# A change to a kernel

A Trainium2 kernel in Tile. Each change is traced through the code before it is run; then its result is given, and at the end why.

## The inputs

From the reference program:

~~~python
kernel_name = 'mk_cond_resid_d1_seqx_r2_c37050'
_drawn_inputs = setup_inputs
def setup_inputs(seed: int=0):
    np.random.seed(seed)
    _w = jnp.asarray
    def _rec_inputs():
        import jax
        import jax.numpy as jnp
        _rk = jax.random.key(seed)
        x = 7.22e-05 + 1 * jax.random.normal(jax.random.fold_in(_rk, 1), (8, 512, 1024), jnp.float32)
        _lenS = 512 - jax.random.randint(jax.random.fold_in(_rk, 7), (8,), 0, max(1, 512 // 4) + 1, jnp.int32)
        _lenS2 = 512 - jax.random.randint(jax.random.fold_in(_rk, 8), (8,), 0, max(1, 512 // 4) + 1, jnp.int32)
        cond_2048 = jax.random.bernoulli(jax.random.fold_in(_rk, 11), 0.5063, (8, 1024)).astype(jnp.float32)
        return (x, cond_2048)
    x, cond_2048 = _rec_inputs()
    def _L0_cond_setup():
        import jax, jax.numpy as jnp
        import numpy as np
        NH = 8
        NEG = -1e+30
        key = jax.random.key(seed)
        k1, k2, k3, k4 = jax.random.split(key, 4)
        B, D, T = (4, 512, 1024)
        x = jax.random.normal(k1, (B, D, T), dtype=jnp.float32)
        mask = jax.random.randint(k2, (B, T), 0, 2).astype(jnp.float32)
        lim = float(np.sqrt(6.0 / (D + D)))
        Wq = jax.random.uniform(k3, (D, D), dtype=jnp.float32, minval=-lim, maxval=lim)
        Wo = jax.random.uniform(k4, (D, D), dtype=jnp.float32, minval=-lim, maxval=lim)
        return {'x': x, 'mask': mask, 'Wq': Wq, 'Wo': Wo}
    _L0_cond_all = _L0_cond_setup()
    _L0_cond_in = {k: v for k, v in _L0_cond_all.items() if k in ('Wq', 'Wo')}
    del _L0_cond_all
    return {'x': x, 'cond_2048': cond_2048, 'L0_cond_Wq': _L0_cond_in['Wq'], 'L0_cond_Wo': _L0_cond_in['Wo']}
def setup_inputs(seed=0):
    import zlib
    import numpy as np
    out = dict(_drawn_inputs(seed))
    spreads = {}
    factors = {}
    for name, (base, spread) in spreads.items():
        noise = np.random.default_rng([zlib.crc32(name.encode()), seed]).standard_normal(out[name].shape)
        drawn = base * np.exp(spread * noise) if base else spread * noise
        out[name] = jnp.asarray(drawn.astype(out[name].dtype))
    for name, factor in factors.items():
        out[name] = (out[name] * factor).astype(out[name].dtype)
    return out
~~~

## The kernel

This version passes the check below.

~~~python
import math
from collections import deque
from contextlib import ExitStack
import concourse.bass as bass
import concourse.tile as tile
from concourse import mybir
from concourse.masks import make_identity
from concourse._compat import with_exitstack
F32 = mybir.dt.float32
AF = mybir.ActivationFunctionType
ALU = mybir.AluOpType
PSUM = bass.MemoryType.PSUM
DRAM = bass.MemoryType.DRAM
NH = 8
NEG = -1e30
BIG = 3.0e38
Q = 32
@with_exitstack
def kernel_body(
    ctx: ExitStack,
    tc: tile.TileContext,
    x: bass.AP,
    mask: bass.AP,
    wq: bass.AP,
    wo: bass.AP,
    out: bass.AP,
):
    nc = tc.nc
    B, D, T = x.shape
    P = 128
    DK = D // NH
    SCALE = 1.0 / math.sqrt(DK)
    ND = D // P
    NT = T // P
    NB = 512
    NN = T // NB
    G = NB // P
    A = P // Q
    const = ctx.enter_context(tc.tile_pool(name="const", bufs=1))
    sb = ctx.enter_context(tc.tile_pool(name="sb", bufs=2))
    ps = ctx.enter_context(tc.tile_pool(name="ps", bufs=2, space=PSUM))
    dr = ctx.enter_context(tc.tile_pool(name="dr", bufs=2, space=DRAM))
    ident = const.tile([P, P], F32, name="ident")
    make_identity(nc, ident)
    wqT = const.tile([P, ND, D], F32, name="wqT")
    woT = const.tile([P, ND, D], F32, name="woT")
    def bank(name):
        return ps.tile([P, NB], F32, tag="t", name=name, bufs=4)
    xs, cqs, ncs, npens = {}, {}, {}, {}
    def load_batch(b):
        xs[b] = []
        for c in range(ND):
            xt = sb.tile([P, T], F32, tag="x", name=f"x_{b}_{c}", bufs=ND)
            nc.sync.dma_start(xt, x[b, c * P : (c + 1) * P, :])
            xs[b].append(xt)
    def load_mask(b):
        cq = sb.tile([P, NT], F32, tag="cq", name=f"cq_{b}")
        with nc.allow_non_contiguous_dma(reason="a column of the mask"):
            nc.sync.dma_start(cq, mask[b].rearrange("(t p) -> p t", p=P))
        n = sb.tile([P, NB], F32, tag="nc", name=f"nc_{b}")
        for r in range(2):
            nc.sync.dma_start(
                n[r * DK : (r + 1) * DK, :],
                mask[b, r * NB : (r + 1) * NB].partition_broadcast(DK),
            )
        nc.gpsimd.tensor_scalar(n, n, -SCALE, None, ALU.mult)
        npen = sb.tile([P, T], F32, tag="npen", name=f"npen_{b}")
        nc.sync.dma_start(npen, mask[b].partition_broadcast(P))
        nc.gpsimd.tensor_scalar(npen, npen, -1.0, NEG, ALU.add, ALU.mult)
        cqs[b], ncs[b], npens[b] = cq, n, npen
    def load_weights(w, nm):
        wn = sb.tile([P, ND, D], F32, tag="r", name=f"{nm}_n")
        nc.sync.dma_start(wn, w.rearrange("(c p) d -> p c d", p=P))
        return wn
    def turn_weights(wn, wT, nm):
        for dc in range(ND):
            pt = bank(f"{nm}_t{dc}")
            for ec in range(ND):
                nc.tensor.transpose(
                    pt[:, ec * P : (ec + 1) * P], wn[:, ec, dc * P : (dc + 1) * P], ident
                )
            if dc % 2:
                nc.scalar.copy(wT[:, dc, :], pt)
            else:
                nc.vector.tensor_copy(wT[:, dc, :], pt)
    q2s, k2s, v4s = {}, {}, {}
    def prep_tasks(b, pr):
        nm = f"{b}_{pr}"
        qT = sb.tile([P, T], F32, tag="qT", name=f"qT_{nm}", bufs=1)
        def project(n):
            cols = slice(n * NB, (n + 1) * NB)
            pq = bank(f"pq_{nm}_{n}")
            for dc in range(ND):
                nc.tensor.matmul(
                    pq,
                    wqT[:, dc, pr * P : (pr + 1) * P],
                    xs[b][dc][:, cols],
                    start=(dc == 0),
                    stop=(dc == ND - 1),
                )
            nc.scalar.copy(qT[:, cols], pq)
            if n < NN - 1:
                return
            for h in range(2):
                rows = slice(h * DK, (h + 1) * DK)
                q2 = sb.tile([P, T], F32, tag="q2", name=f"q2_{nm}_{h}", bufs=3)
                nc.sync.dma_start(q2[0:DK, :], qT[rows, :])
                nc.sync.dma_start(q2[DK:P, 0:NB], qT[rows, NB:T])
                nc.sync.dma_start(q2[DK:P, NB:T], qT[rows, 0:NB])
                k2 = sb.tile([P, NB], F32, tag="k2", name=f"k2_{nm}_{h}", bufs=3)
                nc.gpsimd.tensor_tensor(k2, q2[:, 0:NB], ncs[b], ALU.mult)
                q2s[b, pr, h], k2s[b, pr, h] = q2, k2
        def values():
            v = sb.tile([P, T], F32, tag="v", name=f"v_{nm}", bufs=1)
            nc.vector.transpose(
                v.rearrange("p (j b) -> p b j", j=Q), qT.rearrange("p (b j) -> p b j", j=Q)
            )
            vds[b, pr] = dr.tile([P, T], F32, tag="vd", name=f"vd_{nm}", bufs=3)
            nc.sync.dma_start(vds[b, pr], v)
        return [lambda n=n: project(n) for n in range(NN)] + [values]
    vds = {}
    def spread(b, pr, h):
        if (b, pr) not in vds:
            return
        v4 = sb.tile([P, DK, T // Q], F32, tag="v4", name=f"v4_{b}_{pr}_{h}", bufs=2)
        for a in range(A):
            nc.sync.dma_start(
                v4[a * Q : (a + 1) * Q, :, :].rearrange("i (d j) b -> i d (j b)", d=2),
                vds[b, pr][h * DK : (h + 1) * DK, :].rearrange("(d i) n -> i d n", i=Q),
            )
        v4s[b, pr, h] = v4
    es, rs, sums, ris, tes, rbs, cTs, avs = {}, {}, {}, {}, {}, {}, {}, {}
    def scores(u):
        b, pr, h, c = u
        nm = "%d_%d_%d_%d" % u
        q2, k2 = q2s[b, pr, h], k2s[b, pr, h]
        s = ps.tile([P, T], F32, tag="s", name=f"s_{nm}")
        for r in range(2):
            at = (c * P + r * NB) % T
            nc.tensor.matmul(
                s[:, r * NB : (r + 1) * NB],
                q2[r * DK : (r + 1) * DK, at : at + P],
                k2[r * DK : (r + 1) * DK, :],
                start=True,
                stop=True,
            )
        if c == 0:
            sums[b, pr, h] = sb.tile([P, NT], F32, tag="sum", name=f"sum_{nm}")
            rs[b, pr, h] = sb.tile([P, T // Q, NT, Q], F32, tag="r", name=f"r_{nm}")
        e = sb.tile([P, T], F32, tag="e", name=f"e_{nm}", bufs=4)
        least = sb.tile([P, 1], F32, tag="least", name=f"least_{nm}", bufs=4)
        nc.vector.tensor_tensor_reduce(
            e, s, npens[b], cqs[b][:, c : c + 1], BIG, ALU.add, ALU.min, least
        )
        nc.scalar.activation(
            e, e, AF.Exp, bias=least, scale=-1.0, accum_out=sums[b, pr, h][:, c : c + 1]
        )
        es[u] = e
    def turn(u):
        b, pr, h, c = u
        nc.vector.transpose(
            rs[b, pr, h][:, :, c, :], es.pop(u).rearrange("p (b j) -> p b j", j=Q)
        )
    def invert(head):
        ris[head] = sb.tile([P, NT], F32, tag="ri", name="ri_%d_%d_%d" % head)
        nc.vector.reciprocal(ris[head], sums.pop(head))
    def shares(head):
        b, pr, h = head
        nm = "%d_%d_%d" % head
        ri = ris.pop(head)
        pt = bank(f"pr_{nm}")
        nc.tensor.transpose(pt[:NT, :P], ri, ident)
        rt = sb.tile([NT, P], F32, tag="rt", name=f"rt_{nm}")
        nc.scalar.copy(rt, pt[:NT, :P])
        row = dr.tile([NT, P], F32, tag="row", name=f"row_{nm}")
        nc.sync.dma_start(row, rt)
        if h == 0:
            rbs[b, pr] = sb.tile([P, T], F32, tag="rb", name=f"rb_{nm}", bufs=1)
        nc.sync.dma_start(
            rbs[b, pr][h * DK : (h + 1) * DK, :],
            row.rearrange("t p -> (t p)").partition_broadcast(DK),
        )
    def attend(head, part):
        b, pr, h = head
        nm = "%d_%d_%d" % head
        v4, r = v4s[head], rs[head]
        if part == 0:
            avs[head] = [bank(f"av_{nm}_{a}") for a in range(A)]
        av = avs[head]
        for g in range(part * A // 2, (part + 1) * A // 2):
            for t in range(NT):
                m = t % 2
                for a in range(A):
                    nc.tensor.matmul(
                        av[a][m * DK : (m + 1) * DK, 0 : NT * Q],
                        v4[a * Q : (a + 1) * Q, :, A * t + g],
                        r[a * Q : (a + 1) * Q, A * t + g, :, :].rearrange("p c j -> p (c j)"),
                        start=(g == 0 and t < 2),
                        stop=(g == A - 1 and t >= NT - 2),
                    )
        if part == 0:
            return
        rows = slice(h * DK, (h + 1) * DK)
        if h == 0:
            tes[b, pr] = [
                sb.tile([P, NT, A, Q], F32, tag=f"te{m}", name=f"te{m}_{nm}", bufs=1)
                for m in range(2)
            ]
            cTs[b, pr] = [
                sb.tile([P, NB], F32, tag="cT", name=f"cT_{nm}_{n}", bufs=10) for n in range(NN)
            ]
        te = tes[b, pr]
        for a in range(A):
            for m in range(2):
                nc.scalar.copy(
                    te[m][rows, :, a, :],
                    av[a][m * DK : (m + 1) * DK, 0 : NT * Q].rearrange("p (c j) -> p c j", j=Q),
                )
        del avs[head], rs[head]
        flat = [te[m].rearrange("p c a j -> p (c a j)") for m in range(2)]
        for n in range(NN):
            cols = slice(n * NB, (n + 1) * NB)
            nc.gpsimd.tensor_tensor(
                flat[0][rows, cols], flat[0][rows, cols], flat[1][rows, cols], ALU.add
            )
            nc.gpsimd.tensor_tensor(
                cTs[b, pr][n][rows, :], flat[0][rows, cols], rbs[b, pr][rows, cols], ALU.mult
            )
        if h == 1 and pr == ND - 1:
            outs.extend(lambda ec=ec, n=n: output(b, ec, n) for n in range(NN) for ec in range(ND))
    def output(b, ec, n):
        nm = f"{b}_{ec}_{n}"
        cols = slice(n * NB, (n + 1) * NB)
        xr = sb.tile([P, NB], F32, tag="xr", name=f"xr_{nm}")
        nc.sync.dma_start(xr, x[b, ec * P : (ec + 1) * P, cols])
        po = bank(f"po_{nm}")
        for dc in range(ND):
            nc.tensor.matmul(
                po,
                woT[:, dc, ec * P : (ec + 1) * P],
                cTs[b, dc][n],
                start=(dc == 0),
                stop=(dc == ND - 1),
            )
        o = sb.tile([P, NB], F32, tag="o", name=f"o_{nm}")
        nc.scalar.copy(o, po)
        nc.gpsimd.tensor_tensor(o, o, xr, ALU.add)
        nc.gpsimd.dma_start(out[b, ec * P : (ec + 1) * P, cols], o)
    order = [(b, pr) for b in range(B) for pr in range(ND)]
    heads = [(b, pr, h) for b, pr in order for h in range(2)]
    preps, outs = deque(), deque()
    with tc.manual_schedule():
        wqn = load_weights(wq, "wq")
        load_batch(0)
        load_mask(0)
        won = load_weights(wo, "wo")
        turn_weights(wqn, wqT, "wq")
        for task in prep_tasks(*order[0]):
            task()
        for h in range(2):
            spread(*order[0], h)
        turn_weights(won, woT, "wo")
        last = None
        for i in range(len(heads) + 1):
            head = heads[i] if i < len(heads) else None
            before = heads[i - 1] if i else None
            if head:
                b, pr, h = head
                if h == 0:
                    nxt = order.index((b, pr)) + 1
                    if nxt < len(order):
                        preps.extend(prep_tasks(*order[nxt]))
                elif pr == ND - 2 and b + 1 < B:
                    load_batch(b + 1)
                    load_mask(b + 1)
            for s in range(NT // 2):
                for c in (2 * s, 2 * s + 1):
                    if head:
                        scores((*head, c))
                    if last:
                        turn(last)
                        if last[3] == NT - 1:
                            invert(last[:3])
                    last = (*head, c) if head else None
                if s in (1, 2) and before:
                    attend(before, s - 1)
                    if s == 2 and order.index(before[:2]) + 1 < len(order):
                        spread(*order[order.index(before[:2]) + 1], before[2])
                if s in (0, 3):
                    if preps:
                        preps.popleft()()
                    if outs and not (head and head[2] == 0):
                        outs.popleft()()
                if s == 0 and before:
                    shares(before)
        while outs:
            outs.popleft()()
_INS = ['x', 'cond_2048', 'L0_cond_Wq', 'L0_cond_Wo']
_OUTS = [((8, 512, 1024), 'float32')]
def kernel(**inputs):
    import numpy as _np
    import concourse.bacc as _bacc
    import concourse.tile as _tile
    from concourse import mybir as _mybir
    from concourse.bass_utils import run_bass_kernel_spmd as _run
    nc = _bacc.Bacc("TRN2", target_bir_lowering=False, num_devices=1)
    arrays, args = {}, []
    for name in _INS:
        a = _np.ascontiguousarray(inputs[name])
        arrays[f"in_{name}_dram"] = a
        args.append(nc.dram_tensor(f"in_{name}_dram", a.shape, _mybir.dt.from_np(a.dtype), kind="ExternalInput").ap())
    for i, (shape, dtype) in enumerate(_OUTS):
        dt = _mybir.dt.from_np(_np.dtype(dtype))
        args.append(nc.dram_tensor(f"out_{i}_dram", shape, dt, kind="ExternalOutput").ap())
    with _tile.TileContext(nc) as tc:
        kernel_body(tc, *args)
    r = _run(nc, [arrays], core_ids=[0])
    got = tuple(r.results[0][f"out_{i}_dram"] for i in range(len(_OUTS)))
    return got[0]
~~~

## The check

Each version is built for the chip and then run in the instruction-level simulator with its race detector on. The run must end, and the outputs must be finite and agree with the reference within bounds. A version can fail by a data race, a semaphore race, a deadlock, NaN or inf, wrong values, a read of memory that it has not written, or a refusal by the build. The simulator fills memory that was never written with NaN and refuses most reads of bytes that still belong to an earlier tile. Tile gives a tile its slot at its first write; tiles of one tag take their slots in the order in which the code first writes them, while other ready work may be reordered; a deadlock over slots is found when the kernel is built. The race detector takes semaphore waits and drains, with what follows from them, as order. Queue order serves between TensorE's matmuls and transposes, except in the row-tile case below; on another engine it does not order a compute instruction's write after an earlier compute instruction's read, whatever the distance. It also counts as data races, when nothing orders them, two engines on one PSUM bank and 32-partition quadrant, reads included; two matmuls from different row tiles of one tiling mode into one bank and quadrant; and two Pool instructions in which different Q7 cores both read or both write the same 16 partitions, the cores being counted from each operand's start partition. A wait on an engine's compute instruction covers its earlier compute instructions. Most reads of SBUF or PSUM bytes last written under another tensor's name are refused, padding included.

## Change 1, to the kernel above

~~~diff
--- before.py
+++ after.py
@@ -34,6 +34,8 @@
     NT = T // P
     NB = 512
     NN = T // NB
+    NF = D // DK
+    W = NB // 2
     G = NB // P
     A = P // Q
     const = ctx.enter_context(tc.tile_pool(name="const", bufs=1))
@@ -42,22 +44,29 @@
     dr = ctx.enter_context(tc.tile_pool(name="dr", bufs=2, space=DRAM))
     ident = const.tile([P, P], F32, name="ident")
     make_identity(nc, ident)
-    wqT = const.tile([P, ND, D], F32, name="wqT")
-    woT = const.tile([P, ND, D], F32, name="woT")
+    wqT = const.tile([P, NF, D], F32, name="wqT")
+    woT = const.tile([P, NF, D], F32, name="woT")
+    ris = [const.tile([P, Q], F32, name=f"ri_{i}") for i in range(2)]
+    for ri in ris:
+        nc.gpsimd.memset(ri, 1.0)
     def bank(name):
         return ps.tile([P, NB], F32, tag="t", name=name, bufs=4)
     xs, cqs, ncs, npens = {}, {}, {}, {}
     def load_batch(b):
         xs[b] = []
-        for c in range(ND):
-            xt = sb.tile([P, T], F32, tag="x", name=f"x_{b}_{c}", bufs=ND)
-            nc.sync.dma_start(xt, x[b, c * P : (c + 1) * P, :])
+        for c in range(NF):
+            xt = sb.tile([P, NB], F32, tag="x", name=f"x_{b}_{c}", bufs=NF)
+            for r in range(NN):
+                nc.sync.dma_start(
+                    xt[r * DK : (r + 1) * DK, :],
+                    x[b, c * DK : (c + 1) * DK, r * NB : (r + 1) * NB],
+                )
             xs[b].append(xt)
     def load_mask(b):
         cq = sb.tile([P, NT], F32, tag="cq", name=f"cq_{b}")
         with nc.allow_non_contiguous_dma(reason="a column of the mask"):
             nc.sync.dma_start(cq, mask[b].rearrange("(t p) -> p t", p=P))
-        n = sb.tile([P, NB], F32, tag="nc", name=f"nc_{b}")
+        n = sb.tile([P, NB], F32, tag="nc", name=f"nc_{b}", bufs=1)
         for r in range(2):
             nc.sync.dma_start(
                 n[r * DK : (r + 1) * DK, :],
@@ -79,37 +88,45 @@
                 nc.tensor.transpose(
                     pt[:, ec * P : (ec + 1) * P], wn[:, ec, dc * P : (dc + 1) * P], ident
                 )
-            if dc % 2:
-                nc.scalar.copy(wT[:, dc, :], pt)
-            else:
-                nc.vector.tensor_copy(wT[:, dc, :], pt)
-    q2s, k2s, v4s = {}, {}, {}
+            for h in range(2):
+                for r in range(2):
+                    dst = wT[r * DK : (r + 1) * DK, 2 * dc + h, :]
+                    src = pt[h * DK : (h + 1) * DK, :]
+                    if r:
+                        nc.scalar.copy(dst, src)
+                    else:
+                        nc.vector.tensor_copy(dst, src)
+    qds, q2s, k2s, v4s = {}, {}, {}, {}
+    def load_head(b, pr, h):
+        q2 = sb.tile([P, T], F32, tag="q2", name=f"q2_{b}_{pr}_{h}")
+        k2 = sb.tile([P, NB], F32, tag="k2", name=f"k2_{b}_{pr}_{h}")
+        qd = qds[b, pr][h * DK : (h + 1) * DK, :]
+        nc.sync.dma_start(q2[0:DK, :], qd)
+        nc.sync.dma_start(q2[DK:P, 0:NB], qd[:, NB:T])
+        nc.sync.dma_start(q2[DK:P, NB:T], qd[:, 0:NB])
+        nc.gpsimd.tensor_tensor(k2, q2[:, 0:NB], ncs[b], ALU.mult)
+        q2s[b, pr, h], k2s[b, pr, h] = q2, k2
     def prep_tasks(b, pr):
         nm = f"{b}_{pr}"
         qT = sb.tile([P, T], F32, tag="qT", name=f"qT_{nm}", bufs=1)
-        def project(n):
-            cols = slice(n * NB, (n + 1) * NB)
-            pq = bank(f"pq_{nm}_{n}")
-            for dc in range(ND):
-                nc.tensor.matmul(
-                    pq,
-                    wqT[:, dc, pr * P : (pr + 1) * P],
-                    xs[b][dc][:, cols],
-                    start=(dc == 0),
-                    stop=(dc == ND - 1),
-                )
-            nc.scalar.copy(qT[:, cols], pq)
-            if n < NN - 1:
-                return
-            for h in range(2):
-                rows = slice(h * DK, (h + 1) * DK)
-                q2 = sb.tile([P, T], F32, tag="q2", name=f"q2_{nm}_{h}", bufs=3)
-                nc.sync.dma_start(q2[0:DK, :], qT[rows, :])
-                nc.sync.dma_start(q2[DK:P, 0:NB], qT[rows, NB:T])
-                nc.sync.dma_start(q2[DK:P, NB:T], qT[rows, 0:NB])
-                k2 = sb.tile([P, NB], F32, tag="k2", name=f"k2_{nm}_{h}", bufs=3)
-                nc.gpsimd.tensor_tensor(k2, q2[:, 0:NB], ncs[b], ALU.mult)
-                q2s[b, pr, h], k2s[b, pr, h] = q2, k2
+        def project(i):
+            cols = slice(i * W, (i + 1) * W)
+            pq = [bank(f"pq_{nm}_{i}_{r}") for r in range(NN)]
+            for c in range(NF):
+                for r in range(NN):
+                    rows = slice(r * DK, (r + 1) * DK)
+                    nc.tensor.matmul(
+                        pq[r][:, :W],
+                        wqT[rows, c, pr * P : (pr + 1) * P],
+                        xs[b][c][rows, cols],
+                        start=(c == 0),
+                        stop=(c == NF - 1),
+                    )
+            for r in range(NN):
+                nc.scalar.copy(qT[:, r * NB + i * W : r * NB + (i + 1) * W], pq[r][:, :W])
+            if i == 1:
+                qds[b, pr] = dr.tile([P, T], F32, tag="qd", name=f"qd_{nm}", bufs=3)
+                nc.sync.dma_start(qds[b, pr], qT)
         def values():
             v = sb.tile([P, T], F32, tag="v", name=f"v_{nm}", bufs=1)
             nc.vector.transpose(
@@ -117,7 +134,7 @@
             )
             vds[b, pr] = dr.tile([P, T], F32, tag="vd", name=f"vd_{nm}", bufs=3)
             nc.sync.dma_start(vds[b, pr], v)
-        return [lambda n=n: project(n) for n in range(NN)] + [values]
+        return [lambda i=i: project(i) for i in range(2)] + [values]
     vds = {}
     def spread(b, pr, h):
         if (b, pr) not in vds:
@@ -129,7 +146,7 @@
                 vds[b, pr][h * DK : (h + 1) * DK, :].rearrange("(d i) n -> i d n", i=Q),
             )
         v4s[b, pr, h] = v4
-    es, rs, sums, ris, tes, rbs, cTs, avs = {}, {}, {}, {}, {}, {}, {}, {}
+    es, rs, sums, rbs, cTs, avs = {}, {}, {}, {}, {}, {}
     def scores(u):
         b, pr, h, c = u
         nm = "%d_%d_%d_%d" % u
@@ -147,7 +164,7 @@
         if c == 0:
             sums[b, pr, h] = sb.tile([P, NT], F32, tag="sum", name=f"sum_{nm}")
             rs[b, pr, h] = sb.tile([P, T // Q, NT, Q], F32, tag="r", name=f"r_{nm}")
-        e = sb.tile([P, T], F32, tag="e", name=f"e_{nm}", bufs=4)
+        e = sb.tile([P, T], F32, tag="e", name=f"e_{nm}", bufs=3)
         least = sb.tile([P, 1], F32, tag="least", name=f"least_{nm}", bufs=4)
         nc.vector.tensor_tensor_reduce(
             e, s, npens[b], cqs[b][:, c : c + 1], BIG, ALU.add, ALU.min, least
@@ -158,28 +175,33 @@
         es[u] = e
     def turn(u):
         b, pr, h, c = u
+        r = rs[b, pr, h].rearrange("p (n m) c j -> p n m c j", m=2)[:, :, :, c, :]
+        other = Q * ((c + NT // 2) % NT - c)
+        pattern = [list(d) for d in r.ap]
+        pattern[2][0] += other
         nc.vector.transpose(
-            rs[b, pr, h][:, :, c, :], es.pop(u).rearrange("p (b j) -> p b j", j=Q)
+            bass.AP(r.tensor, r.offset, pattern),
+            es.pop(u).rearrange("p (n m j) -> p n m j", m=2, j=Q),
         )
     def invert(head):
-        ris[head] = sb.tile([P, NT], F32, tag="ri", name="ri_%d_%d_%d" % head)
-        nc.vector.reciprocal(ris[head], sums.pop(head))
-    def shares(head):
         b, pr, h = head
         nm = "%d_%d_%d" % head
-        ri = ris.pop(head)
-        pt = bank(f"pr_{nm}")
-        nc.tensor.transpose(pt[:NT, :P], ri, ident)
-        rt = sb.tile([NT, P], F32, tag="rt", name=f"rt_{nm}")
-        nc.scalar.copy(rt, pt[:NT, :P])
+        ri = ris[h]
+        nc.vector.reciprocal(ri[:, :NT], sums.pop(head))
+        rt = sb.tile([P, Q], F32, tag="rt", name=f"rt_{nm}")
+        nc.vector.transpose(rt, ri)
         row = dr.tile([NT, P], F32, tag="row", name=f"row_{nm}")
-        nc.sync.dma_start(row, rt)
-        if h == 0:
-            rbs[b, pr] = sb.tile([P, T], F32, tag="rb", name=f"rb_{nm}", bufs=1)
-        nc.sync.dma_start(
-            rbs[b, pr][h * DK : (h + 1) * DK, :],
-            row.rearrange("t p -> (t p)").partition_broadcast(DK),
-        )
+        for a in range(A):
+            nc.sync.dma_start(row[:, a * Q : (a + 1) * Q], rt[a * Q : a * Q + NT, :])
+        rb = sb.tile([P, NB], F32, tag="rb", name=f"rb_{nm}", bufs=1)
+        for r in range(NN):
+            nc.sync.dma_start(
+                rb[r * DK : (r + 1) * DK, :],
+                row[r * NT // 2 : (r + 1) * NT // 2, :]
+                .rearrange("t p -> (t p)")
+                .partition_broadcast(DK),
+            )
+        rbs[head] = rb
     def attend(head, part):
         b, pr, h = head
         nm = "%d_%d_%d" % head
@@ -187,65 +209,62 @@
         if part == 0:
             avs[head] = [bank(f"av_{nm}_{a}") for a in range(A)]
         av = avs[head]
-        for g in range(part * A // 2, (part + 1) * A // 2):
-            for t in range(NT):
-                m = t % 2
+        for t in range(NT):
+            for m in range(2):
+                k = A * t + 2 * part + m
                 for a in range(A):
                     nc.tensor.matmul(
                         av[a][m * DK : (m + 1) * DK, 0 : NT * Q],
-                        v4[a * Q : (a + 1) * Q, :, A * t + g],
-                        r[a * Q : (a + 1) * Q, A * t + g, :, :].rearrange("p c j -> p (c j)"),
-                        start=(g == 0 and t < 2),
-                        stop=(g == A - 1 and t >= NT - 2),
+                        v4[a * Q : (a + 1) * Q, :, k],
+                        r[a * Q : (a + 1) * Q, k, :, :].rearrange("p c j -> p (c j)"),
+                        start=(part == 0 and t == 0),
+                        stop=(part == 1 and t == NT - 1),
                     )
         if part == 0:
             return
-        rows = slice(h * DK, (h + 1) * DK)
-        if h == 0:
-            tes[b, pr] = [
-                sb.tile([P, NT, A, Q], F32, tag=f"te{m}", name=f"te{m}_{nm}", bufs=1)
-                for m in range(2)
-            ]
-            cTs[b, pr] = [
-                sb.tile([P, NB], F32, tag="cT", name=f"cT_{nm}_{n}", bufs=10) for n in range(NN)
-            ]
-        te = tes[b, pr]
+        te = sb.tile([P, NT, A, Q], F32, tag="te", name=f"te_{nm}", bufs=1)
         for a in range(A):
-            for m in range(2):
-                nc.scalar.copy(
-                    te[m][rows, :, a, :],
-                    av[a][m * DK : (m + 1) * DK, 0 : NT * Q].rearrange("p (c j) -> p c j", j=Q),
+            nc.scalar.copy(
+                te[:, :, a, :], av[a][:, 0 : NT * Q].rearrange("p (c j) -> p c j", j=Q)
+            )
+        del avs[head], rs[head]
+        te = te.rearrange("p c a j -> p (c a j)")
+        tx = sb.tile([P, NB], F32, tag="tx", name=f"tx_{nm}", bufs=1)
+        nc.sync.dma_start(tx[0:DK, :], te[DK:P, NB:T])
+        nc.sync.dma_start(tx[DK:P, :], te[0:DK, NB:T])
+        nc.gpsimd.tensor_tensor(tx, tx, te[:, 0:NB], ALU.add)
+        cTs[head] = []
+        for i in range(2):
+            cols = slice(i * W, (i + 1) * W)
+            cT = sb.tile([P, W], F32, tag="cT", name=f"cT_{nm}_{i}", bufs=20)
+            nc.gpsimd.tensor_tensor(cT, tx[:, cols], rbs[head][:, cols], ALU.mult)
+            cTs[head].append(cT)
+        del rbs[head]
+        if h == 1 and pr == ND - 1:
+            outs.extend(lambda ec=ec, i=i: output(b, ec, i) for i in range(2) for ec in range(ND))
+    def output(b, ec, i):
+        nm = f"{b}_{ec}_{i}"
+        x3 = x[b, ec * P : (ec + 1) * P, :].rearrange("p (r t) -> p r t", r=NN)
+        o3 = out[b, ec * P : (ec + 1) * P, :].rearrange("p (r t) -> p r t", r=NN)
+        cols = slice(i * W, (i + 1) * W)
+        xr = sb.tile([P, NN, W], F32, tag="xr", name=f"xr_{nm}")
+        nc.sync.dma_start(xr, x3[:, :, cols])
+        po = [bank(f"po_{nm}_{r}") for r in range(NN)]
+        for f in range(NF):
+            for r in range(NN):
+                rows = slice(r * DK, (r + 1) * DK)
+                nc.tensor.matmul(
+                    po[r][:, :W],
+                    woT[rows, f, ec * P : (ec + 1) * P],
+                    cTs[b, f // 2, f % 2][i][rows, :],
+                    start=(f == 0),
+                    stop=(f == NF - 1),
                 )
-        del avs[head], rs[head]
-        flat = [te[m].rearrange("p c a j -> p (c a j)") for m in range(2)]
-        for n in range(NN):
-            cols = slice(n * NB, (n + 1) * NB)
-            nc.gpsimd.tensor_tensor(
-                flat[0][rows, cols], flat[0][rows, cols], flat[1][rows, cols], ALU.add
-            )
-            nc.gpsimd.tensor_tensor(
-                cTs[b, pr][n][rows, :], flat[0][rows, cols], rbs[b, pr][rows, cols], ALU.mult
-            )
-        if h == 1 and pr == ND - 1:
-            outs.extend(lambda ec=ec, n=n: output(b, ec, n) for n in range(NN) for ec in range(ND))
-    def output(b, ec, n):
-        nm = f"{b}_{ec}_{n}"
-        cols = slice(n * NB, (n + 1) * NB)
-        xr = sb.tile([P, NB], F32, tag="xr", name=f"xr_{nm}")
-        nc.sync.dma_start(xr, x[b, ec * P : (ec + 1) * P, cols])
-        po = bank(f"po_{nm}")
-        for dc in range(ND):
-            nc.tensor.matmul(
-                po,
-                woT[:, dc, ec * P : (ec + 1) * P],
-                cTs[b, dc][n],
-                start=(dc == 0),
-                stop=(dc == ND - 1),
-            )
-        o = sb.tile([P, NB], F32, tag="o", name=f"o_{nm}")
-        nc.scalar.copy(o, po)
+        o = sb.tile([P, NN, W], F32, tag="o", name=f"o_{nm}")
+        for r in range(NN):
+            nc.scalar.copy(o[:, r, :], po[r][:, :W])
         nc.gpsimd.tensor_tensor(o, o, xr, ALU.add)
-        nc.gpsimd.dma_start(out[b, ec * P : (ec + 1) * P, cols], o)
+        nc.gpsimd.dma_start(o3[:, :, cols], o)
     order = [(b, pr) for b in range(B) for pr in range(ND)]
     heads = [(b, pr, h) for b, pr in order for h in range(2)]
     preps, outs = deque(), deque()
@@ -258,6 +277,8 @@
         for task in prep_tasks(*order[0]):
             task()
         for h in range(2):
+            load_head(*order[0], h)
+        for h in range(2):
             spread(*order[0], h)
         turn_weights(won, woT, "wo")
         last = None
@@ -266,6 +287,8 @@
             before = heads[i - 1] if i else None
             if head:
                 b, pr, h = head
+                if i and i + 1 < len(heads):
+                    load_head(*heads[i + 1])
                 if h == 0:
                     nxt = order.index((b, pr)) + 1
                     if nxt < len(order):
@@ -291,8 +314,6 @@
                         preps.popleft()()
                     if outs and not (head and head[2] == 0):
                         outs.popleft()()
-                if s == 0 and before:
-                    shares(before)
         while outs:
             outs.popleft()()
 _INS = ['x', 'cond_2048', 'L0_cond_Wq', 'L0_cond_Wo']
~~~

### Trace

**1. The diff, hunk by hunk** (B=8, D=512, T=1024, DK=64, ND=4, NT=8, NN=2, A=4)
- Constants: `NF`=8, `W`=256.
- `wqT` and `woT` become [128,8,512]. Two constant `ri_i` [128,32] are memset to 1. `x` becomes 8 slots of [128,512], with the halves of T on the partition halves.
- `nc` gets `bufs=1`.
- `turn_weights` makes four copies out of `pt`, on VectorE and ScalarE. `load_head` is new, with `q2` and `k2` at 2 slots, read from DRAM tag `qd`. `project` uses two banks and K=64 row tiles.
- The task list is `project(0)`, `project(1)`, `values`.
- The dictionaries are renamed; `e` gets 3 slots.
- `turn` writes through a hand-built pattern. `invert` absorbs `shares`; `rt` is [128,32] and `rb` is [128,512] with 1 slot.
- `attend` gets a new `k` and new flags, with `te`, `tx` and `cT` [128,256]×20. `output` uses two banks.
- Schedule: `load_head` calls are added and `shares` is removed.

**2. SBUF, bytes per partition.**
- Constants: 512+16384+16384+256 = 33536.
- Pool: x 16384, nc 2048, npen 8192, r 65536, qT 4096, q2 8192, k2 4096, v 4096, v4 16384, e 12288, rt 256, rb 2048, te 4096, tx 2048, cT 20480, xr 4096, o 4096, cq/sum/least about 256. Sum 178688.
- The total is 212224, against about 212992 usable (208 KiB). The earlier version sums to 212800, so the change shrinks the total and it fits.

**3. Weights and projection.**
- `wT[r*64+k, 2*dc+h, e] = pt[h*64+k, e] = W[e, (2dc+h)*64+k]`, held on both partition halves.
- `xt[r*64+k, col] = x[b, c*64+k, r*512+col]`, so `pq[r]` sums over c=0..7 for times r*512+i*256 onward. This matches `qT[:, r * NB + i * W : ...]`; i=1, r=1 covers 768..1023.
- Row tiles r=0 and r=1 write separate live tiles, so they use separate banks.
- Do VectorE and ScalarE collide on `pt[h*DK:...]`? The Trainium skill, "PSUM — Partial Sum Buffer", states that two reading engines on one bank and quadrant collide. Both reads are on one tile, and Tile serializes two engines on a bank within a tensor, which closes it.

**4. `turn` and `attend`.**
- The strides of `r` are n 512, m 256, j 1. For c=0, `other`=+128 and odd blocks land at chunk 4. For c=7, `other`=−128 and they land at chunk 3.
- The largest offset is 15·512+384+96+31 = 8191, inside 8192. Every chunk of every block is written once, and no later dim steps a partition row.
- `k = A*t + 2*part + m` has parity m and covers 0..31.
- `start` fires at part 0, t=0 for m=0 (partitions 0–63) and m=1 (64–127). These are different quadrants, so neither clears the other's bits.
- `te[0:64]` holds even sums in query order; `te[64:128]` holds odd sums shifted by 512.
- `tx[0:64] = te[64:128, 512:] + te[0:64, :512]` gives queries 0..511, and `tx[64:128]` gives 512..1023. The halves add up correctly.

**5. `invert` and `output`.**
- `rt[a*32+t, j] = ri[a*32+j, t]`, so `row[t, a*32+j]` belongs to query t·128+a·32+j.
- Columns 8..31 of `ri` were written by the memset under the same name.
- `row[0:4]` and `row[4:8]` feed the two halves of `rb`, in the layout of `tx`.
- `woT[rows, f, ...]` pairs with head `(f//2, f%2)`, features f·64 onward. `o[:, r, :]` matches `x3[:, r, cols]`. The values are consistent with the earlier version.

**6. Slots other than `nc`.**
- `q2`/`k2`: `load_head(heads[i+1])` at the top of trip i takes the slot of head i−1, whose scores were all written in trip i−1.
- `qds[(0,1)]` is made at trip 0, s=3 and first read in trip 1.
- `rb`: written at s=0 and last read at s=2 of the same trip.
- Tag `t`: the four `av` banks live from s=1 to s=2; `project` and `output` run at s=0 and s=3.
- `cT`: 16 tiles of batch b, plus 4, fill 20 slots. The 21st is written on GpSimd at trip (b+1,1,1), s=2, and waits for the matmuls of `output(b,3,0)` at s=3. Those need `po` banks, freed by the `te` copies, and nothing later on GpSimd. The wait resolves across engines.

**7. `nc` with one slot.** When is `nc_0` last read? The read of `ncs[b]` has moved from `project` into `load_head`.
- Trip i=5, head (0,2,1): `load_head(0,3,0)` reads `nc_0`. Then `elif pr == ND - 2` runs `load_mask(1)`, which issues `nc.sync.dma_start(n[...])` into `nc_1` and `nc.gpsimd.tensor_scalar(n, n, -SCALE, ...)`.
- Trip i=6, head (0,3,0): `load_head(0,3,1)` issues three `q2` DMAs on sync, then `nc.gpsimd.tensor_tensor(k2, q2[:, 0:NB], ncs[b], ...)` with b=0. This reads `nc_0` again.
- So the first write of `nc_1` is traced one trip before the last read of `nc_0`, and there is one slot. Before the change both `k2` of (0,3) were made in trip 4, with two slots.
- On sync: the `nc_1` DMA waits for the release of `nc_0`. That waits for the `k2` product of (0,3,1), which waits for `q2` DMAs traced behind the `nc_1` DMA on the same queue.
- On GpSimd: the scale of `nc_1` stands ahead of that product and waits for the `nc_1` DMA.
- Unlike the `cT` wait in step 6, both cycles pass through the waiting engine's own later instruction.
- They break only if trip 6's work is moved ahead of `load_mask(1)` on both queues. Tile may reorder ready work in general, but all of this is traced under `with tc.manual_schedule():`. The body of `manual_schedule` is not printed.

**8. Weighing.** Space, indices, flags and bank use close in steps 2 to 6. The one open fault is the single `nc` slot, first met at the change from batch 0 to batch 1. In the order the code writes, it is a closed cycle on two queues, and it would be found when the kernel is built. If the scheduler hoists `load_head(0,3,1)`, the kernel should pass. The riskiest access would then be the hand-built pattern in `turn`, bounded by `other = Q * ((c + NT // 2) % NT - c)`. The forecast is a deadlock over the `nc` slot.

Verdict before the run: it deadlocks (chance of passing: 36 in 100).

### Result

The version deadlocked.

~~~text
DeadlockException: Deadlock detected!
Tile nc_1_1423 (needed by I-1424, InstDMACopy from kernel.py::71) is waiting for a slot of tag 'nc' of pool 'sb' (bufs=1); all of that tag's slots are held by nc_0_107.
Tile te_0_2_1_1881 (needed by I-1882, InstTensorCopy from kernel.py::227) is waiting for a slot of tag 'te' of pool 'sb' (bufs=1); all of that tag's slots are held by te_0_2_0_1627.
Tile pq_1_0_1_0_1915 (needed by I-1917, InstMatmult from kernel.py::118) is waiting for a slot of tag 't' of pool 'ps' (bufs=4); all of that tag's slots are held by av_0_2_1_0_1733, av_0_2_1_1_1734, av_0_2_1_2_1735, av_0_2_1_3_1736.
If the tiles on a line above must be live at the same time, raise bufs= for their tag or give some of them another tag.
  line 336, in kernel: with _tile.TileContext(nc) as tc:
~~~

## Trying a fix

Step 7 found it: `nc_1` waits for the only `nc` slot, held by `nc_0`, which `load_head(0,3,1)` still has to read; the `te` and `pq` lines likely follow. `load_mask` must come after that read. A second slot would bring 212224 to 214272 bytes, past about 208 KiB.

~~~diff
--- before.py
+++ after.py
@@ -296,4 +296,5 @@
                 elif pr == ND - 2 and b + 1 < B:
                     load_batch(b + 1)
+                if h == 0 and pr == ND - 1 and b + 1 < B:
                     load_mask(b + 1)
             for s in range(NT // 2):
~~~

Trip 6 now traces `load_head(0,3,1)`, the last reader of `nc_0`, before `load_mask(1)`; trip 7 reads `nc_1`, and `npen_1` is first needed in trip 8. `load_batch` stays, so the projection in trip 6 finds its `x`. Space is unchanged. What the deadlock hid remains the risk: the `cT` wait across engines, and the hand-built pattern and bank use, which the simulator has not yet tried. Chance of passing: 77 in 100.

The patched version passed the check.

The pass confirms that tracing `load_mask(b + 1)` after the last read of the old `nc` tile cures the fault for the check, with `bufs=1` kept; it was not run on a chip. The `cq` and `npen` loads move with the `nc` load, so each is traced one trip later, although their two-slot tags did not need it. Freeing about 1,500 bytes for a second `nc` slot would be another mend.

## Why change 1 failed

The deciding rule follows from the single slot: where the code's order is kept, the next tile's first write must be traced after the old tile's last read, unless the old tile's release needs neither the waiting write nor an instruction that waits for it, nor anything that stands, on any queue, behind either. The check's statement on slots and first writes gives the basis.

Before the change two things protected these lines: `nc` had two slots, and `project` had already made both `k2` of (0,3) in trip 4.

No slot assignment exists for the failing order.

On a chip. The build stops while the instructions are being ordered, so no program exists and nothing reaches a chip.

The trace in hindsight. Step 7 decided it, with the right trips (5 and 6). It left open whether `manual_schedule` would keep the code's order; the deadlock is consistent with its reading that `load_head(0,3,1)` was not hoisted, so the chance of passing was set too high. The message names the slot and its holder, but neither of the two queue cycles. Its other two lines follow from the first: the `tx` DMAs that read `te_0_2_0` are traced behind the `nc_1` DMA on sync, and the four `av` banks are released by the copies into `te_0_2_1`. Step 1 is wrong that the dictionaries are renamed, though nothing rests on it: `qds` is added, `tes` is dropped, and `ris` becomes a list of two constant tiles.

Step 2's total and step 6's slot counts agree with the pass of the patched version, which left both unchanged. That includes the `cT` wait of step 6, where the matmuls that release the slots stand on another engine's queue.

To carry over. When a change lowers a tag's `bufs` or moves a tile's reader later in a manually scheduled kernel, find the trip of the next tile's first write and the trip of the old tile's last read. With one slot, trace the write after that read, or show that the old tile's release needs neither the waiting write nor an instruction that waits for it, nor anything that stands, on any queue, behind either.
